# A change to a kernel

A Trainium2 kernel in raw Bass. Each change is traced through the code before it is run; then its result is given, and at the end why.

## The inputs

From the reference program:

~~~python
kernel_name = 'mk_adj_ffn_d2_adj_r2_1c24be'
~~~

The reference program's inputs, by name, type and shape:

~~~text
x: float32 [4096, 128]
adj: float32 [4096, 4096]
L0_gnn_W_in1: float32 [128, 256]
L0_gnn_b_in1: float32 [256]
L0_gnn_W_out1: float32 [256, 256]
L0_gnn_b_out1: float32 [256]
L0_gnn_W_self1: float32 [128, 256]
L0_gnn_b_self1: float32 [256]
L0_gnn_g1: float32 [256]
L0_gnn_be1: float32 [256]
L0_gnn_W_in2: float32 [256, 128]
L0_gnn_b_in2: float32 [128]
L0_gnn_W_out2: float32 [128, 128]
L0_gnn_b_out2: float32 [128]
L0_gnn_W_self2: float32 [256, 128]
L0_gnn_b_self2: float32 [128]
L0_gnn_g2: float32 [128]
L0_gnn_be2: float32 [128]
L0_ffn_gate_w: float32 [128, 8]
L0_ffn_gate_b: float32 [8]
L0_ffn_w1: float32 [8, 128, 512]
L0_ffn_b1: float32 [8, 512]
L0_ffn_w2: float32 [8, 512, 128]
L0_ffn_b2: float32 [8, 128]
L1_gnn_W: float32 [128]
L1_ffn_route_id: int32 [64]
L1_ffn_Wi: float32 [256, 128]
L1_ffn_bi: float32 [256]
L1_ffn_Wr: float32 [2, 16, 256, 256]
L1_ffn_br: float32 [2, 16, 256]
L1_ffn_Ws: float32 [2, 1, 256, 256]
L1_ffn_bs: float32 [2, 1, 256]
L1_ffn_Wo: float32 [128, 256]
L1_ffn_bo: float32 [128]
~~~

## The kernel

This version passes the check below. Parts that the changes do not touch are left out, as marked.

~~~python
from contextlib import ExitStack
import concourse.bass as bass
from concourse import mybir
F32 = mybir.dt.float32
BF16 = mybir.dt.bfloat16
I8 = mybir.dt.int8
I32 = mybir.dt.int32
U32 = mybir.dt.uint32
ALU = mybir.AluOpType
ACT = mybir.ActivationFunctionType
AX = mybir.AxisListType
ds = bass.ds
P = 128
N = 4096
D = 128
DH = 256
NT = N // P
BT = 4
BW = BT * P
NB = N // BW
HT = NT // 2
# ... lines 22 to 27 left out
CAP = -(-5 * N // (4 * E1))
# ... lines 29 to 39 left out
SEG = N // 64
SB = BW // SEG
KH = DH // P
L2 = 2
SH = SB // 2
NG = L2 * SB // SH
# ... lines 46 to 59 left out
def build(nc, A, out):
    ctx = ExitStack()
    with ctx:
# ... lines 63 to 66 left out
        def sem(name):
            return ctx.enter_context(nc.semaphore(name))
# ... lines 69 to 71 left out
        w_d = nc.dram_tensor("w_d", [L2 * E2, P, KH * DH], F32).ap()
        ring = [[sb(f"ring{s}{h}", [P, HALF]) for h in range(2)] for s in range(2)]
        S = sb("S", [P, NT * D])
        U = sb("U", [P, NT * D])
        R = sb("R", [P, NT * D])
        ident = sb("ident", [P, P])
# ... lines 78 to 80 left out
        W = sb("W", [P, 2 * DH + KH * 2 * D])
        W_io = W[:, 0:DH]
        W_s1 = W[:, DH:2 * DH]
        W_us = W[:, 2 * DH:].rearrange("p (k c) -> p k c", k=KH, c=2 * D)
        w_s = W[:, 0:L2 * KH * DH]
# ... lines 86 to 115 left out
        at = 7 * BW + BT * ROW
# ... lines 117 to 130 left out
        at = 0
# ... lines 132 to 137 left out
        at = 7 * BW
# ... lines 139 to 156 left out
        b_r = part(at + KH, L2 * KH * E2)
        at += KH + L2 * KH * E2
        b_s = part(at, L2 * KH)
        w_g = part(at + L2 * KH, 1)
        at += L2 * KH + 1
        route_sb = part(at, N // SEG)[0:1].bitcast(I32)
        assert at + N // SEG <= WORK
        F2_INPUTS = [(w_i, "WiT"), (w_o, "WoT"), (b_o, "bo_bc"), (b_i, "bi"), (b_r, "br"), (b_s, "bs"),
                     (w_g, "gnn_W"), (route_sb[:, :], "route")]
        oT, x3_even, hn3, hT3, ob = [part(BW * i, BW) for i in range(5)]
# ... lines 167 to 172 left out
        wst = [ring[0][1][:, KH * DH * i:KH * DH * (i + 1)] for i in range(L2 * SB)]
        SLICE = 4
        NS = L2 * E2 // SLICE
        def slice_of(i):
            l, c = i // (NS // L2), i % (NS // L2)
            return ring[0][l][:, c * SLICE * KH * DH:(c + 1) * SLICE * KH * DH].rearrange("p (e n) -> p e n", e=SLICE, n=KH * DH)
        STORED = ((), (), (0,), (1,), (2, 3), (4,), (5, 6), (7,))
        HC = D // 2
        NQ = NT // 2
        QP = NQ // 4
        SW = BW // 2
        tf = [ring[0][0][:, NQ * HC * i:NQ * HC * (i + 1)] for i in range(4)]
        T1, T2, T3, T4n = [v.rearrange("p (q c) -> p q c", q=NQ, c=HC) for v in tf]
        def form_buffer(v):
            return v.rearrange("p (q c) -> p q c", q=QP, c=SW)
        at = 4 * NQ * HC
        S1 = [form_buffer(ring[0][0][:, at + QP * SW * i:at + QP * SW * (i + 1)]) for i in range(2)]
        at += 2 * QP * SW
        S2 = [form_buffer(ring[0][0][:, at + QP * SW * i:at + QP * SW * (i + 1)]) for i in range(2)]
        at = KH * BW + 2 * BW
# ... lines 193 to 200 stand in the diff
        rows_of = S.rearrange("p (q j d c) -> p q j d c", q=NQ, j=2, d=2, c=HC)
        B11, B12, B21, B22 = rows_of[:, :, 0, 0, :], rows_of[:, :, 0, 1, :], rows_of[:, :, 1, 0, :], rows_of[:, :, 1, 1, :]
        SPLIT = range(1, NB)
        def quarters_done(b, qq):
            return 3 + (b - 1) * 4 + qq + 1
        def group_rows(g, m):
            at = m * BW + g * SH % SB * SEG
            return (h_b, h_a)[g * SH // SB][:, at:at + SH * SEG]
        HW = BW // 2
        H2 = BT // 2
        def turned(k, g, pair, m):
            if k == NB:
                return (T, PA)[g % 2][m][:, pair * P:(pair + 1) * P]
            return T[g % 2][:, (pair * KH + m) * P:(pair * KH + m + 1) * P]
        h_last = ring[1][0][:, 0:KH * BW]
        b_last = small[:, 48:48 + L2 * KH * SB].rearrange("p (lm s) -> p lm s", lm=L2 * KH, s=SB)
        raw = [U[:, KH * BW + BW * i:KH * BW + BW * (i + 1)] for i in range(2)]
        mv3 = e_rows[0][:, 0:2 * NT]
        rstd3, nm3, ve3 = [e_rows[0][:, NT * i:NT * (i + 1)] for i in range(2, 5)]
        def tiles(ap, n=BT, w=D):
# ... lines 221 to 247 left out
        PA = [pb(f"PA{i}", [P, BW]) for i in range(2)]
        SR = pb("SR", [P, BW])
        SM = pb("SM", [P, BW])
        T = [pb(f"T{i}", [P, BW]) for i in range(2)]
        O = [pb(f"O{i}", [P, BW]) for i in range(2)]
        HB = [PA[0], PA[1], SR, SM]
        LB = [SR, SM, O[0], O[1]]
        YB = [O[0], O[1], T[0]]
# ... lines 256 to 322 left out
        s_ein = [sem(f"s_ein{i}") for i in range(2)]
        s_xTp = sem("s_xTp")
        s_xT = sem("s_xT")
        s_h1 = sem("s_h1")
        s_hm = sem("s_hm")
        s_yp = sem("s_yp")
        s_ye = sem("s_ye")
        s_y = sem("s_y")
        s_sc2 = [sem(f"s_sc2{i}") for i in range(2)]
        s_wts3 = sem("s_wts3")
        s_yin = [sem(f"s_yin{c}") for c in range(len(CHUNKS))]
        s_mv3 = sem("s_mv3")
        s_rstd3 = sem("s_rstd3")
        s_pow3 = sem("s_pow3")
        s_hid = sem("s_hid")
        s_hid2 = sem("s_hid2")
        s_quart3 = sem("s_quart3")
        s_agg3 = sem("s_agg3")
        s_tform = sem("s_tform")
        s_form = sem("s_form")
# ... lines 343 to 349 stand in the diff
        s_mv4 = sem("s_mv4")
        s_rstd4 = sem("s_rstd4")
        s_hn3 = sem("s_hn3")
        s_hn3p = sem("s_hn3p")
        s_hT3 = sem("s_hT3")
        s_h0p = sem("s_h0p")
        s_h0 = sem("s_h0")
        s_wself = sem("s_wself")
        s_pre = sem("s_pre")
        s_wkept = sem("s_wkept")
        s_wg = [sem(f"s_wg{g}") for g in range(NG)]
        s_wu = sem("s_wu")
        s_l = sem("s_l")
        s_lv = sem("s_lv")
        s_bl = sem("s_bl")
        s_la = sem("s_la")
        s_rc = sem("s_rc")
        s_rt = sem("s_rt")
        s_last = [sem(f"s_last{h}") for h in range(2)]
        s_fin = sem("s_fin")
# ... lines 370 to 385 left out
        def cols_of(k):
            return slice(blk(k) * BW, (blk(k) + 1) * BW)
        ticks = {nc.sync: sem("tick_sp"), nc.scalar: sem("tick_act"), nc.gpsimd: sem("tick_pool"), nc.vector: sem("tick_dve")}
        def alone(eng):
            eng.sem_inc(ticks[eng], 1)
# ... lines 391 to 401 left out
        def _(sp):
# ... lines 403 to 519 left out
            def load_group(k, g):
                if k > 1:
                    sp.wait_ge(s_wu, (k - 2) * (L2 * SB) + (g + 1) * SH)
                    alone(sp)
                for n in range(g * SH, (g + 1) * SH):
                    l, s = n // SB, n % SB
                    e = sp.value_load(route_sb[0:1, ds((k - 1) * SB + s, 1)], min_val=0, max_val=E2 - 1)
                    sp.dma_start(wst[n], w_d[ds(e + l * E2, 1)].rearrange("o p n -> (o p) n")).then_inc(s_wg[g], 16)
            def refill3(b, q):
# ... lines 529 to 532 left out
                else:
                    sp.wait_ge(s_agg3, 1)
# ... lines 535 to 564 left out
        def _(act):
            def check(k, q):
# ... lines 567 to 574 left out
                for col in range(q * NC // 2, (q + 1) * NC // 2):
                    src = ring[slot][col // NC][:, col % NC * CW:(col % NC + 1) * CW]
                    act.drain()
                    last = nc.scalar.activation(junk, src, ACT.Gelu, scale=GELU_SCALE, accum_out=csum[slot][:, col:col + 1])
                if q == 3:
                    last.then_inc(s_cnt, 1)
            def evac_hT(k):
                act.wait_ge(s_hTp, k + 1)
                nc.scalar.copy(hT[k % 2], T[0][:, :]).then_inc(s_hT, 1)
            def normalise(k):
                act.wait_ge(s_rstd, k + 1)
                alone(act)
                for t in range(BT):
                    zt = z1[:, t * DH:(t + 1) * DH]
                    last = nc.scalar.activation(zt, zt, ACT.Identity, bias=nm[:, t:t + 1], scale=rstd[:, t:t + 1])
                last.then_inc(s_z, 1)
            def relu_h1(k):
# ... lines 592 to 594 left out
                for f in range(KH):
                    last = nc.scalar.activation(h1T[:, f * BW:(f + 1) * BW], T[f][:, :], ACT.Relu,
                                                bias=gb1[:, KH + f:KH + f + 1], scale=gb1[:, f:f + 1])
# ... lines 598 to 612 left out
            def step2(k, slot, rnd, prev, nxt):
# ... lines 614 to 617 left out
                nc.scalar.copy(p2T, PA[1 - slot][:, :]).then_inc(s_p2, 1)
                act.wait_ge(s_hn2p, k)
                nc.scalar.copy(hnT, T[1][:, :]).then_inc(s_hn2T, 1)
                if k == NB:
                    act.wait_ge(s_shift, 1)
                    for t in range(BT):
                        at = (NB - 1) * BW + t * D
                        last = nc.scalar.activation(rows[:, t * ROW:t * ROW + D], S[:, at:at + D], ACT.Identity,
                                                    bias=placed[:, BT + t:BT + t + 1], scale=rstd[:, t:t + 1])
# ... lines 627 to 630 left out
            def expert(e, par):
                act.wait_ge(s_xTp, e + 1)
                nc.scalar.copy(e_xT[:, 0:BW], T[0][:, :])
                nc.scalar.copy(e_xT[:, BW:CAP], T[1][:, 0:CAP - BW]).then_inc(s_xT, 1)
# ... lines 635 to 652 left out
            for c, (lo, hi) in enumerate(CHUNKS):
                if c >= FIRST:
                    act.wait_ge(s_rstd3, c + 1)
                    alone(act)
                    for t in range(lo, hi):
                        last = nc.scalar.activation(S[:, t * D:(t + 1) * D], R[:, t * D:(t + 1) * D], ACT.Identity,
                                                    bias=nm3[:, t:t + 1], scale=rstd3[:, t:t + 1])
                    last.then_inc(s_hid2, 1)
            def last_inputs():
                for h in range(2):
                    act.wait_ge(s_hn3p, NB + h)
                    nc.scalar.copy(hT3[:, h * HW:(h + 1) * HW], T[h][:, h * HW:(h + 1) * HW]).then_inc(s_hT3, 1)
                for h in range(2):
                    act.wait_ge(s_h0p, NB + h)
                    for m in range(KH):
                        last = nc.scalar.activation(h_last[:, m * BW + h * HW:m * BW + (h + 1) * HW], O[h][:, m * HW:(m + 1) * HW],
# ... lines 669 to 675 left out
            def scaled_sum(k):
                act.wait_ge(s_agg3, k)
                act.wait_ge(s_oTt, k)
                nc.scalar.activation(oT, PA[1][:, :], ACT.Copy, scale=w_g[:, 0:1]).then_inc(s_oT, 1)
            def step3(k, slot, rnd, prev, nxt):
                if not prev:
                    for s in range(SB):
                        e = act.value_load(route_sb[0:1, ds((NB - 1) * SB + s, 1)], min_val=0, max_val=E2 - 1)
                        last = nc.scalar.copy(b_last[:, :, s:s + 1], b_r.rearrange("p (lm e) -> p lm e", lm=L2 * KH, e=E2)[:, :, ds(e, 1)])
                    last.then_inc(s_bl, 1)
                    return
                if k == NB:
                    last_inputs()
                    return
                if k == 1:
                    scaled_sum(1)
                act.wait_ge(s_hn3p, k)
                nc.scalar.copy(hT3, T[1][:, :]).then_inc(s_hT3, 1)
                act.wait_ge(s_h0p, k)
                for m in range(KH):
                    last = nc.scalar.activation(h_a[:, m * BW:(m + 1) * BW], O[m][:, :], ACT.Relu, bias=b_i[:, m:m + 1])
                last.then_inc(s_h0, 1)
                for n in range(L2 * SB):
                    l, s = n // SB, n % SB
# ... lines 700 to 708 stand in the diff
                        alone(act)
                    for m in range(KH):
                        src = turned(k, n // SH, s % SH // 2, m)[:, s % 2 * SEG:(s % 2 + 1) * SEG]
                        last = nc.scalar.activation(dst[:, m * BW + s * SEG:m * BW + (s + 1) * SEG], src, ACT.Relu,
                                                    bias=b_r[:, ds(e + (l * KH + m) * E2, 1)])
                    if s % SH == SH - 1:
                        last.then_inc(s_l, 1)
            peeled(act, step3, lambda k: step3(k, 0, 0, True, False))
            act.wait_ge(s_out, NB + 2)
            alone(act)
            store_half(act, 1)
        @block.gpsimd
        def _(pool):
            nc.gpsimd.memset(ident[:, :], 0.0)
            nc.gpsimd.memset(onesb[:, :], 1.0)
            nc.gpsimd.memset(ones[:, :], 1.0)
            nc.gpsimd.memset(neg_half[:, 0:8], -0.5)
            pool.drain()
            nc.gpsimd.affine_select(out=ident[:, :], in_=ident[:, :], compare_op=ALU.not_equal, fill=1.0, base=0,
# ... lines 728 to 745 left out
            nc.gpsimd.affine_select(out=minus, in_=ident[:, :], compare_op=ALU.not_equal, fill=-1.0, base=-LAST,
                                    pattern=[[0, P]], channel_multiplier=1)
            pool.drain()
            nc.gpsimd.tensor_copy(identb, ident[:, :])
# ... lines 750 to 755 left out
            def moments(k):
# ... lines 757 to 763 left out
                nc.gpsimd.tensor_tensor(nm, nm, rstd[:, 0:BT], ALU.mult).then_inc(s_rstd, 1)
            def own_T2(k):
# ... lines 766 to 768 left out
                nc.gpsimd.tensor_tensor(tiles(own), tiles(U[:, at]), ne[:, blk(k) * BT:(blk(k) + 1) * BT].unsqueeze(2).to_broadcast([P, BT, D]), ALU.mult)
# ... lines 770 to 806 left out
            for c, (lo, hi) in enumerate(CHUNKS):
# ... lines 808 to 812 left out
                else:
# ... lines 814 to 816 left out
                    nc.gpsimd.tensor_tensor(nm3[:, lo:hi], nm3[:, lo:hi], rstd3[:, lo:hi], ALU.mult).then_inc(s_rstd3, 1)
# ... lines 818 to 831 left out
            for h in range(2):
                some = slice(h * H2, (h + 1) * H2)
                inv_sqrt(H2, mv8[:, some, 1], s_mv4, NB + h, s_rstd4, first_power + NB + h, ve[:, some], rstd[:, some])
# ... lines 835 to 837 left out
        def _(dve):
# ... lines 839 to 852 left out
            def normalise_x(c):
                dve.wait_ge(s_rstd0, c + 1)
                alone(dve)
                for t in range(*XPARTS[c]):
                    tile = S[:, t * D:t * D + LAST]
                    last = nc.vector.tensor_scalar(tile, tile, mv0[:, 2 * t:2 * t + 1], rstd0[:, t:t + 1], ALU.subtract, ALU.mult)
# ... lines 859 to 875 left out
            def mask_block(slot, th, tmp):
                for h in range(2):
                    with dve.Fori(0, HT) as t:
# ... lines 879 to 881 left out
                        nc.vector.tensor_tensor(piece, piece, tmp, ALU.mult)
                        dve.drain()
            def verdict(k):
# ... lines 885 to 897 left out
                nc.vector.tensor_tensor(tiles(empties), identb.unsqueeze(1).to_broadcast([P, BT, P]), nn.unsqueeze(2).to_broadcast([P, BT, P]),
                                        ALU.mult).then_inc(s_diag, 1)
# ... lines 900 to 916 left out
            def masked_products(k):
                nc.vector.tensor_scalar(fix_acc, aT, sel, None, ALU.mult)
                dve.drain()
                row_of_sums(fix_acc)
                nc.vector.tensor_scalar(thr, fix_acc, EPS, THRESH, ALU.add, ALU.mult)
# ... lines 922 to 924 left out
                with dve.Fori(0, D) as d:
                    nc.vector.memset(fix_acc, 0.0)
                    dve.drain()
                    for h in range(2):
                        with dve.Fori(0, HT) as t:
                            nc.vector.scalar_tensor_tensor(fix_acc, ring[slot_of(k)][h][:, ds(t * BW, BW)],
                                                           S[:, ds(t * D + d + h * HT * D, 1)], fix_acc, ALU.mult, ALU.add)
                            dve.drain()
                    row_of_sums(fix_acc)
                    nc.vector.scalar_tensor_tensor(aT, fix_acc, ident[:, ds(d, 1)], aT, ALU.mult, ALU.add)
# ... lines 935 to 953 left out
            def scales(k):
                slot = k % 2
                tb = slice(blk(k) * BT, (blk(k) + 1) * BT)
# ... lines 957 to 960 left out
                nc.vector.tensor_tensor(ws_, ms, rs_, ALU.mult)
# ... lines 962 to 966 left out
                nc.vector.tensor_tensor(rb[:, tb], rs_, rw_, ALU.mult)
                dve.drain()
                nc.vector.tensor_tensor(rbp[slot], rb[:, tb], nn, ALU.mult)
                dve.drain()
                nc.vector.tensor_tensor(rbp[slot], rbp[slot], ne[:, tb], ALU.add)
            def self_rows(k):
                for u in range(2):
                    dve.wait_ge(s_self, k * 2 + u + 1)
                    alone(dve)
                    some = slice(u * 2 * DH, (u + 1) * 2 * DH)
                    nc.vector.tensor_copy(z1[:, some], O[u][:, :]).then_inc(s_zpre, 1)
                dve.drain()
            def out_tiles(k):
                for t in range(BT):
# ... lines 981 to 984 left out
                    nc.vector.scalar_tensor_tensor(zt, O[t // 2][:, t % 2 * DH:(t % 2 + 1) * DH], rbp[k % 2][:, t:t + 1], zt,
                                                   ALU.mult, ALU.add).then_inc(s_o1u, 1)
                dve.drain()
            def moments(k):
                stats(lambda t: z1[:, t * DH:(t + 1) * DH], BT)
                dve.drain()
                nc.vector.tensor_scalar(nm, mv8[:, 0:BT, 0], -1.0, None, ALU.mult).then_inc(s_mv, 1)
            def layer2_inputs(k):
                dve.drain()
                for u in range(2):
# ... lines 995 to 997 left out
                    cols = slice(blk(k) * BW + u * 2 * D, blk(k) * BW + (u + 1) * 2 * D)
# ... lines 999 to 1004 left out
            def aggregate(k):
                dve.wait_ge(s_agg, k + 1)
                alone(dve)
                nc.vector.tensor_copy(aT, PA[k % 2][:, :]).then_inc(s_raw, 1)
            def empty_rows(k):
                dve.wait_ge(s_hT, k + 1)
                alone(dve)
                nc.vector.tensor_tensor(pA, SR[:, :], hT[k % 2], ALU.mult)
# ... lines 1013 to 1070 left out
            def normed_rows(x1, tiles_of):
                for t in tiles_of:
                    nc.vector.tensor_scalar(rows[:, t * ROW:t * ROW + D], x1[t], mv8[:, t, 0:1], rstd[:, t:t + 1], ALU.subtract, ALU.mult)
            def add_branch(k):
# ... lines 1075 to 1079 left out
                for t in range(BT):
                    c = slice(t * D, (t + 1) * D)
                    last = nc.vector.scalar_tensor_tensor(o2[:, c], T[0][:, c], rb4[:, t:t + 1], R[:, ds(j * BW + t * D, D)], ALU.mult, ALU.add)
# ... lines 1083 to 1086 left out
                for t in range(BT):
                    nc.vector.scalar_tensor_tensor(ot[t], ot[t], mv8[:, t, 0:1], g2, ALU.subtract, ALU.mult)
                dve.drain()
                lnorm_scale(k, 0)
                for t in range(BT):
                    nc.vector.scalar_tensor_tensor(ot[t], ot[t], rstd[:, t:t + 1], be2, ALU.mult, ALU.add)
# ... lines 1093 to 1098 left out
            def route(k):
# ... lines 1100 to 1105 left out
                nc.vector.tensor_tensor(e3(shift), bct(gsum), bce(mv8[:, 0:BT, 0]), ALU.mult)
                nc.vector.tensor_copy(rows3[:, :, D + 1], tok)
                if k == NB:
                    nc.vector.tensor_scalar(placed[:, 0:BT], mv8[:, 0:BT, 0], -1.0, None, ALU.mult)
                dve.drain()
                lnorm_scale(k, 1)
                nc.vector.tensor_tensor(e3(shift), e3(shift), bce(rstd[:, 0:BT]), ALU.mult)
                if k == NB:
                    nc.vector.tensor_tensor(placed[:, BT:2 * BT], placed[:, 0:BT], rstd[:, 0:BT], ALU.mult).then_inc(s_shift, 1)
# ... lines 1115 to 1120 left out
                nc.vector.tensor_tensor(e3(lg), e3(SR[:, 0:BT * E1]), bce(rstd[:, 0:BT]), ALU.mult)
# ... lines 1122 to 1130 left out
                nc.vector.tensor_tensor(sc, sc, w8, ALU.mult)
# ... lines 1132 to 1137 left out
                nc.vector.tensor_tensor(cw, ends, oh, ALU.mult)
# ... lines 1139 to 1149 left out
                nc.vector.tensor_tensor(cw, cw, oh, ALU.mult)
# ... lines 1151 to 1155 left out
                nc.vector.scalar_tensor_tensor(idx, over, NOWHERE, slot_f, ALU.mult, ALU.add).then_inc(s_idx, 1)
# ... lines 1157 to 1173 left out
            def self_weights():
                dve.wait_ge(s_wself, 16)
                alone(dve)
                for l in range(L2):
                    for kk in range(KH):
                        diag = w_s[:, (l * KH + kk) * DH + kk * P:(l * KH + kk) * DH + (kk + 1) * P]
                        nc.vector.tensor_tensor(diag, diag, ident[:, :], ALU.add)
# ... lines 1181 to 1191 left out
            nc.vector.memset(small[:, 16:20], 0.0).then_inc(s_oT, 2)
            nc.vector.memset(small[:, 20:24], 0.0).then_inc(s_oTt, 1)
# ... lines 1194 to 1198 left out
            def expert(e, par, rnd):
# ... lines 1200 to 1205 left out
                def scale(n):
                    for q in range(*parts_of(e)[n]):
                        yq = e_y[par][:, q * D:(q + 1) * D]
                        nc.vector.tensor_scalar(yq, yq, e_tags[par][:, q, 0:1], None, ALU.mult)
                    dve.drain()
                def finite(n):
                    lo, hi = parts_of(e)[n]
                    y, odd, lim, sub = [v[:, lo * D:hi * D] for v in (e_y[par], e_odd, e_lim, e_sub)]
                    nc.vector.tensor_scalar(odd, y, 0.0, 0.0, ALU.mult, ALU.not_equal)
                    nc.vector.tensor_scalar(lim, y, BIG, -BIG, ALU.min, ALU.max)
                    dve.drain()
                    nc.vector.scalar_tensor_tensor(sub, y, INF, lim, ALU.is_le, ALU.mult)
# ... lines 1218 to 1226 left out
                if e == E1 - 2:
                    read(0)
                    dve.drain()
                    scale(0)
# ... lines 1231 to 1233 left out
                    scale(1)
                    finite(1)
                elif e < E1 - 1:
                    read(0)
                    dve.drain()
                    scale(0)
                    read(1).then_inc(s_ye, 1)
                    finite(0)
                    scale(1)
                    finite(1)
                else:
                    for n in range(len(LPARTS)):
                        read(n)
                        dve.drain()
                        scale(n)
                        finite(n)
            def add_self(i):
                l = i // (NS // L2)
# ... lines 1252 to 1267 left out
            for l in range(L2):
# ... lines 1269 to 1272 left out
            def add_y(c):
                cols = slice(CHUNKS[c][0] * D, CHUNKS[c][1] * D)
                dve.wait_ge(s_yin[c], 16)
                nc.vector.tensor_tensor(R[:, cols], R[:, cols], S[:, cols], ALU.add)
            def moments_y(c):
# ... lines 1278 to 1287 left out
                if c >= FIRST:
                    last = nc.vector.tensor_scalar(nm3[:, lo:hi], tiles(mv3, NT, 2)[:, lo:hi, 0], -1.0, None, ALU.mult)
# ... lines 1290 to 1292 left out
            for c in range(1, len(CHUNKS)):
                moments_y(c)
                if c == FIRST:
                    for first in range(FIRST):
                        dve.wait_ge(s_rstd3, first + 1)
                        alone(dve)
                        for t in range(*CHUNKS[first]):
                            tc = slice(t * D, (t + 1) * D)
                            last = nc.vector.tensor_scalar(S[:, tc], R[:, tc], mv3[:, 2 * t:2 * t + 1], rstd3[:, t:t + 1], ALU.subtract, ALU.mult)
                        last.then_inc(s_hid, 1)
            def raw_rows(k, g):
                dve.wait_ge(s_wu, (k - 1) * (L2 * SB) + (g + 1) * SH)
                alone(dve)
                if g >= 2:
                    dve.wait_ge(s_rt, (k - 1) * NG + g - 1)
                    alone(dve)
                nc.vector.tensor_copy(raw[g % 2], LB[g][:, :]).then_inc(s_rc, 1)
            def relu_rows(k, g):
                l, s = g * SH // SB, g * SH % SB
                dve.wait_ge(s_rt, (k - 1) * NG + g + 1)
                alone(dve)
                for m in range(KH):
                    src = (T, PA)[g % 2][m][:, 0:SH * SEG]
                    bias = b_last[:, l * KH + m, s:s + SH].unsqueeze(2).to_broadcast([P, SH, SEG])
                    add = nc.vector.tensor_tensor(tiles(group_rows(g, m), SH, SEG), tiles(src, SH, SEG), bias, ALU.add)
                    if m == 0:
                        add.then_inc(s_la, 1)
                dve.drain()
                rows = group_rows(g, KH - 1)
# ... lines 1322 to 1332 stand in the diff
                    alone(dve)
                    nc.vector.tensor_tensor(x3[:, at], O[h][:, at], R[:, ds((NB - 1) * BW + h * HW, HW)], ALU.add)
                    dve.drain()
                    stats(lambda t: x3[:, t * D:(t + 1) * D], (h + 1) * H2, h * H2).then_inc(s_mv4, 1)
                for h in range(2):
                    dve.wait_ge(s_rstd4, NB + h)
                    alone(dve)
                    for t in range(h * H2, (h + 1) * H2):
                        c = slice(t * D, (t + 1) * D)
                        last = nc.vector.tensor_scalar(hn3[:, c], x3[:, c], mv8[:, t, 0:1], rstd[:, t:t + 1], ALU.subtract, ALU.mult)
                    last.then_inc(s_hn3, 1)
                out_rows3(NB - 1)
                dve.wait_ge(s_bl, 1)
                alone(dve)
                for l in range(L2):
                    for g in (2 * l, 2 * l + 1):
                        raw_rows(NB, g)
# ... lines 1350 to 1359 stand in the diff
                alone(dve)
                nc.vector.tensor_tensor(T1, B12, B11, ALU.subtract)
                nc.vector.tensor_tensor(T3, B22, B12, ALU.subtract)
                dve.drain()
                nc.vector.tensor_tensor(T2, B22, T1, ALU.subtract)
                dve.drain()
                nc.vector.tensor_tensor(T4n, B21, T2, ALU.subtract).then_inc(s_tform, 1)
            def sum_forms(b, qq):
                c = (b - 1) * 4 + qq
                q11, q12, q21, q22 = parts(qq)
                dve.wait_ge(s_ring[1][qq], b * 16 + 128)
                alone(dve)
                if c >= 2:
                    dve.wait_ge(s_quart3, 3 + c - 1)
                    alone(dve)
                nc.vector.tensor_tensor(S1[c % 2], q21, q22, ALU.add).then_inc(s_form, 1)
            def cross_forms(b, qq):
                q11, q12, q21, q22 = parts(qq)
                nc.vector.tensor_tensor(q21, q11, q21, ALU.subtract).then_inc(s_form, 1)
                dve.drain()
            def second_forms(b, qq):
                c = (b - 1) * 4 + qq
                q11, q12, q21, q22 = parts(qq)
                nc.vector.tensor_tensor(S2[c % 2], S1[c % 2], q11, ALU.subtract).then_inc(s_form, 1)
                dve.drain()
            def third_forms(b, qq):
                c = (b - 1) * 4 + qq
                q11, q12, q21, q22 = parts(qq)
                nc.vector.tensor_tensor(S4[c % 2], q12, S2[c % 2], ALU.subtract).then_inc(s_form, 1)
# ... lines 1389 to 1400 stand in the diff
                alone(dve)
                nc.vector.tensor_tensor(x3, T[0][:, :], R[:, ds((k - 1) * BW, BW)], ALU.add).then_inc(s_x3, 1)
                dve.drain()
                stats(lambda t: x3[:, t * D:(t + 1) * D], BT).then_inc(s_mv4, 1)
            def normed(k):
                x3 = x3_of(k)
                dve.wait_ge(s_rstd4, k)
                alone(dve)
                for t in range(BT):
                    c = slice(t * D, (t + 1) * D)
                    last = nc.vector.tensor_scalar(hn3[:, c], x3[:, c], mv8[:, t, 0:1], rstd[:, t:t + 1], ALU.subtract, ALU.mult)
                last.then_inc(s_hn3, 1)
            def out_rows3(k):
                dve.wait_ge(s_x3b, k)
                alone(dve)
                if k > 1:
                    dve.wait_ge(s_stored, (k - 1) * 16)
                    alone(dve)
                dve.wait_ge(s_fin, k)
                alone(dve)
                nc.vector.tensor_tensor(ob, (PA[0] if k == NB - 1 else SR)[:, :], x3_of(k), ALU.add).then_inc(s_out, 1)
                dve.drain()
            def split_step(k):
# ... lines 1424 to 1426 left out
                cross_forms(k, 1)
                second_forms(k, 1)
                third_forms(k, 1)
                aggregate_rows(k)
                if k > 1:
                    out_rows3(k - 1)
                normed(k)
                sum_forms(k, 2)
                cross_forms(k, 2)
                second_forms(k, 2)
                third_forms(k, 2)
                sum_forms(k, 3)
                cross_forms(k, 3)
                second_forms(k, 3)
                raw_rows(k, 0)
                third_forms(k, 3)
                raw_rows(k, 1)
                if k + 1 in SPLIT:
                    sum_forms(k + 1, 0)
                    cross_forms(k + 1, 0)
# ... lines 1447 to 1452 stand in the diff
                    third_forms(k + 1, 0)
            row_forms()
            sum_forms(1, 0)
            cross_forms(1, 0)
            second_forms(1, 0)
            third_forms(1, 0)
            for k in SPLIT:
                split_step(k)
            add_outer(NB - 1)
            last_hn3()
            dve.wait_ge(s_x3b, NB)
            alone(dve)
            dve.wait_ge(s_stored, (NB - 1) * 16)
            alone(dve)
            for h in range(2):
                at = slice(h * BW // 2, (h + 1) * BW // 2)
                dve.wait_ge(s_fin, NB + h)
                alone(dve)
                nc.vector.tensor_tensor(ob[:, at], T[h][:, at], x3_of(NB)[:, at], ALU.add).then_inc(s_out, 1)
            dve.drain()
        @block.tensor
        def _(pe):
# ... lines 1475 to 1484 left out
            def keep_warm(n, moving, bank):
                for _ in range(n):
                    nc.tensor.matmul(bank[:, :], ident[:, :], moving, start=True, stop=True)
# ... lines 1488 to 1498 left out
            def products(X, slot, lo, hi, s_quarter, order=range(NT), bank=None):
                out_T = PA[slot if bank is None else bank]
                for n in range(lo, hi):
                    t = order[n]
                    mm = nc.tensor.matmul(out_T[:, :], X[:, t * D:(t + 1) * D], ring[slot][t // HT][:, (t % HT) * BW:(t % HT + 1) * BW],
                                          start=n == 0, stop=n == NT - 1)
                    if n % QT == QT - 1 and n < NT - 1:
                        mm.then_inc(s_quarter, 1)
                return mm
            def products1(k, lo, hi):
                slot = slot_of(k)
                for t in range(lo, hi):
# ... lines 1511 to 1520 left out
                    mm = nc.tensor.matmul(PA[k % 2][:, :], S[:, t * D:(t + 1) * D], ring[slot][t // HT][:, (t % HT) * BW:(t % HT + 1) * BW],
                                          start=t == 0, stop=t == NT - 1)
                return mm
            def self_rows(k):
                pe.wait_ge(s_wready, 1)
                pe.wait_ge(s_hT, k + 1)
                for t in range(BT):
                    if k > 0 and t % 2 == 0:
                        pe.wait_ge(s_u2u, (k - 1) * 2 + t // 2 + 1)
                    mm = nc.tensor.matmul(O[t // 2][:, t % 2 * DH:(t % 2 + 1) * DH], hT[k % 2][:, t * P:(t + 1) * P], W_s1, start=True, stop=True)
                    if t % 2 == 1:
                        mm.then_inc(s_self, 1)
# ... lines 1533 to 1538 left out
            def turn_h(k):
# ... lines 1540 to 1543 left out
                for t in range(BT):
                    at = blk(k) * BW + t * P
                    last = nc.tensor.transpose(T[0][:, t * P:(t + 1) * P], S[:, at:at + P], ident[:, :])
                last.then_inc(s_hTp, 1)
            def turn_z(k):
                pe.wait_ge(s_z, k + 1)
                pe.wait_ge(s_hT, min(k + 2, NB))
                for f in range(KH):
                    for t in range(BT):
                        last = nc.tensor.transpose(T[f][:, t * P:(t + 1) * P], z1[:, t * DH + f * P:t * DH + (f + 1) * P], ident[:, :])
                last.then_inc(s_zT, 1)
            def layer2_products(k):
                pe.wait_ge(s_h1T, k + 1)
                for t in range(BT):
# ... lines 1558 to 1560 left out
                    for f in range(KH):
                        mm = nc.tensor.matmul(o, h1T[:, f * BW + t * P:f * BW + (t + 1) * P], W_us[:, f, :], start=f == 0, stop=f == KH - 1)
                    if t % 2 == 1:
                        mm.then_inc(s_u2, 1)
# ... lines 1565 to 1576 left out
            for _ in range(WARM):
                nc.tensor.matmul(PA[1][:, 0:P], ident[:, :], ident[:, :], start=True, stop=True)
# ... lines 1579 to 1581 left out
            def tail_a(k):
                pe.wait_ge(s_p2, k + 2)
                pe.wait_ge(s_t2u, k)
                for t in range(BT):
                    last = nc.tensor.transpose(T[0][:, t * P:(t + 1) * P], p2T[:, t * P:(t + 1) * P], ident[:, :])
                last.then_inc(s_t2, 1)
            def tail_b(k):
                pe.wait_ge(s_x1, k + 1)
                for t in range(BT):
                    at = (k - 1) * BW + t * P
                    last = nc.tensor.transpose(T[1][:, t * P:(t + 1) * P], S[:, at:at + P], ident[:, :])
# ... lines 1593 to 1636 left out
            def last2(k):
                tail_a(k)
                keep_warm(6, S[:, 0:BW], PA[0])
                tail_b(k)
                tail_c(k)
                keep_warm(1, S[:, 0:BW], PA[0])
                tail_d(k)
            peeled(pe, step2, last2)
            def turn_rows(par, rnd):
                pe.wait_ge(s_rin[par], rnd * 16 + 16)
                xr = e_rows[par]
                for q in range(CT):
                    bank, c = (T[0], q) if q < BT else (T[1], 0)
                    last = nc.tensor.transpose(bank[:, c * P:(c + 1) * P], xr[:, q * ROW:q * ROW + D], ident[:, :])
                last.then_inc(s_xTp, 1)
            def expert(e, par, rnd, more):
# ... lines 1653 to 1666 left out
                for bank, (lo, hi) in zip(O, EPARTS):
                    for q in range(lo, hi):
                        c = q - lo
                        for f in range(FK):
                            mm = nc.tensor.matmul(bank[:, c * D:(c + 1) * D], e_hm[:, f * CAP + q * P:f * CAP + (q + 1) * P],
                                                  e_w2[par][:, f * D:(f + 1) * D], start=f == 0, stop=f == FK - 1)
                    mm.then_inc(s_yp, 1)
            def last_expert(e, par):
# ... lines 1675 to 1681 left out
                def second(n):
# ... lines 1683 to 1686 left out
                    for q in range(lo, hi):
                        c = q - lo
                        for f in range(FK):
                            mm = nc.tensor.matmul(YB[n][:, c * D:(c + 1) * D], e_hm[:, f * CAP + q * P:f * CAP + (q + 1) * P],
                                                  e_w2[par][:, f * D:(f + 1) * D], start=f == 0, stop=f == FK - 1)
                    mm.then_inc(s_yp, 1)
# ... lines 1693 to 1699 left out
                keep_warm(10, ring[1][0][:, 0:BW], PA[0])
            keep_warm(12, S[:, 0:BW], PA[0])
# ... lines 1702 to 1705 left out
            keep_warm(2, ring[1][0][:, 0:BW], PA[0])
            def products3(k, bank, lo, hi):
                for t in range(lo, hi):
# ... lines 1709 to 1716 left out
                    mm = nc.tensor.matmul(PA[bank][:, :], S[:, t * D:(t + 1) * D], ring[1][t // HT][:, (t % HT) * BW:(t % HT + 1) * BW],
                                          start=t == 0, stop=t == NT - 1)
                    if t % QT == QT - 1 and t < NT - 1:
                        mm.then_inc(s_quart3, 1)
                return mm
            def pair(bank, cols, low, low_in, high, high_in, start=False):
                nc.tensor.matmul(bank[0:HC, cols], low, low_in, start=start, stop=False, skip_group_check=True)
                return nc.tensor.matmul(bank[HC:P, cols], high, high_in, start=start, stop=False, skip_group_check=True)
            def first_pairs(k, qq, lo=0, hi=QP):
# ... lines 1726 to 1728 left out
                for q in range(lo, hi):
                    pair(PA[0], slice(0, SW), B11[:, qq * QP + q, :], q11[:, q, :], T2[:, qq * QP + q, :], S2[c % 2][:, q, :],
                         start=qq == 0 and q == 0)
            def cross_pairs(k, qq):
                c = (k - 1) * 4 + qq
                s3 = parts(qq)[2]
                pe.wait_ge(s_form, 4 * c + 2)
                for q in range(0, QP, 2):
                    mm = pair(PA[0], slice(SW, BW), T3[:, qq * QP + q, :], s3[:, q, :], T3[:, qq * QP + q + 1, :], s3[:, q + 1, :])
                if qq == 3:
                    mm.then_inc(s_cross, 1)
            def right_pairs(k, qq, lo=0, hi=QP):
                c = (k - 1) * 4 + qq
                q22 = parts(qq)[3]
                if qq == 0:
                    pe.wait_ge(s_oT, k + 2)
                pe.wait_ge(s_form, 4 * c + 1)
                for q in range(lo, hi):
                    pair(PA[1], slice(SW, BW), T4n[:, qq * QP + q, :], q22[:, q, :], T1[:, qq * QP + q, :], S1[c % 2][:, q, :],
                         start=qq == 0 and q == 0)
            def left_pairs(k, qq, lo=0, hi=QP):
                c = (k - 1) * 4 + qq
                q12 = parts(qq)[1]
                pe.wait_ge(s_form, 4 * c + 4)
                for q in range(lo, hi):
# ... lines 1754 to 1768 stand in the diff
                    last = nc.tensor.transpose(O[h][:, t * P:(t + 1) * P], oT[:, t * P:(t + 1) * P], ident[:, :])
                last.then_inc(s_oTt, 1)
            def turn_hn3_half(h):
                pe.wait_ge(s_hn3, NB + h)
                pe.wait_ge(s_l, (NB - 1) * NG - 1 + h)
                for t in range(h * H2, (h + 1) * H2):
                    last = nc.tensor.transpose(T[h][:, t * P:(t + 1) * P], hn3[:, t * P:(t + 1) * P], ident[:, :])
                last.then_inc(s_hn3p, 1)
            def h0_half(h):
                pe.wait_ge(s_hT3, NB + h)
                for m in range(KH):
                    last = nc.tensor.matmul(O[h][:, m * HW:(m + 1) * HW], w_i[:, m * P:(m + 1) * P], hT3[:, h * HW:(h + 1) * HW], start=True, stop=True)
                last.then_inc(s_h0p, 1)
            def turn_sum(k):
                pe.wait_ge(s_oT, k + 2)
                if k > 1:
                    pe.wait_ge(s_l, (k - 1) * NG - 1)
                for t in range(BT):
                    last = nc.tensor.transpose(T[0][:, t * P:(t + 1) * P], oT[:, t * P:(t + 1) * P], ident[:, :])
                last.then_inc(s_oTt, 1)
            def turn_hn3(k):
                pe.wait_ge(s_hn3, k)
                for t in range(BT):
                    last = nc.tensor.transpose(T[1][:, t * P:(t + 1) * P], hn3[:, t * P:(t + 1) * P], ident[:, :])
                last.then_inc(s_hn3p, 1)
            def h0(k):
                pe.wait_ge(s_hT3, k)
                for m in range(KH):
                    for h in range(2):
                        at = m * P + h * HC
                        last = nc.tensor.matmul(O[m][h * HC:(h + 1) * HC, :], w_i[:, at:at + HC], hT3, start=True, stop=True)
                last.then_inc(s_h0p, 1)
            def routed(k, g):
                l, half = g * SH // SB, g % (SB // SH)
# ... lines 1803 to 1808 left out
                if l == 1:
                    pe.wait_ge(s_l, (k - 1) * NG + g - SB // SH + 1)
                    if k == NB:
                        pe.wait_ge(s_lv, g - SB // SH + 1)
                pe.wait_ge(s_wg[g], 16 * SH * k)
                for pair in range(SH // 2):
                    s0 = half * SH + 2 * pair
                    n0 = l * SB + s0
                    for kk in range(KH):
                        for c in range(2):
                            s = s0 + c
                            mm = nc.tensor.matmul(LB[g][c * SEG:(c + 1) * SEG, pair * DH:(pair + 1) * DH],
                                                  src[:, kk * BW + s * SEG:kk * BW + (s + 1) * SEG],
                                                  wst[n0 + c][:, kk * DH:(kk + 1) * DH], start=kk == 0, stop=kk == KH - 1)
                            if kk == KH - 1:
                                mm.then_inc(s_wu, 1)
            def turn_routed(k, g):
                pe.wait_ge(s_rc, (k - 1) * NG + g + 1)
                for c in range(SH // 2 * KH):
                    last = nc.tensor.transpose(turned(k, g, c // KH, c % KH), raw[g % 2][:, c * P:(c + 1) * P], ident[:, :])
                last.then_inc(s_rt, 1)
            def out_proj(k):
                if k < NB:
                    pe.wait_ge(s_l, k * NG)
                for t in range(BT):
                    if k == NB and t % 2 == 0:
                        pe.wait_ge(s_l, (k - 1) * NG + 3 + t // 2)
                        pe.wait_ge(s_lv, 3 + t // 2)
                    for kk in range(KH):
                        for h in range(2):
                            at = kk * BW + t * P + h * HC
                            mm = nc.tensor.matmul((T[t // 2] if k == NB else PA[0] if k == NB - 1 else SR)[h * HC:(h + 1) * HC, t * D:(t + 1) * D], h_a[:, at:at + HC],
                                                  w_o[:, kk * D:(kk + 1) * D], start=kk == 0, stop=kk == KH - 1)
                    if t == BT - 1 or k == NB and t == 1:
                        mm.then_inc(s_fin, 1)
            def layer(k, l):
                routed(k, 2 * l)
                routed(k, 2 * l + 1)
            def split_block(k):
                pe.wait_ge(s_tform, 1)
# ... lines 1849 to 1856 stand in the diff
                if k > 1:
                    out_proj(k - 1)
                left_pairs(k, 0)
                right_pairs(k, 1)
                first_pairs(k, 1)
                turn_hn3(k)
                cross_pairs(k, 1)
                left_pairs(k, 1, 0, 2)
                h0(k)
                left_pairs(k, 1, 2)
                right_pairs(k, 2)
                layer(k, 0)
                first_pairs(k, 2)
                turn_routed(k, 0)
                turn_routed(k, 1)
                cross_pairs(k, 2)
                left_pairs(k, 2)
                first_pairs(k, 3)
                cross_pairs(k, 3)
                layer(k, 1)
                right_pairs(k, 3)
                if k == NB - 1:
                    left_pairs(k, 3)
                turn_routed(k, 2)
                turn_routed(k, 3)
# ... lines 1882 to 1888 stand in the diff
                turn_hn3_half(0)
                keep_warm(1, S[:, 0:BW], PA[1])
                turn_hn3_half(1)
                h0_half(0)
                h0_half(1)
                out_proj(NB - 1)
                layer(k, 0)
                turn_routed(k, 0)
                turn_routed(k, 1)
                layer(k, 1)
                turn_routed(k, 2)
                turn_routed(k, 3)
                out_proj(k)
            pe.wait_ge(s_oT, 1)
            products3(0, 1, 0, NT).then_inc(s_agg3, 1)
            for k in SPLIT:
                split_block(k)
            last3(NB)
def kernel(**inputs):
    import numpy as _np
# ... lines 1909 to 1916 left out
    def by_part(W):
        return W.reshape(-1, P, W.shape[1]).transpose(1, 0, 2)
    def rep(v):
        return _np.broadcast_to(v.reshape(-1, P).T[:, :, None], (P, v.size // P, P)).reshape(P, -1)
    L = {
# ... lines 1922 to 1945 left out
        "Wr": g["L1_ffn_Wr"].reshape(L2, E2, DH, KH, P).transpose(0, 4, 1, 3, 2).reshape(L2, P, E2 * KH * DH),
        "br": g["L1_ffn_br"].reshape(L2, E2, KH, P).transpose(3, 0, 2, 1).reshape(P, L2 * KH * E2),
        "WsT": g["L1_ffn_Ws"].reshape(L2, DH, KH, P).transpose(3, 0, 2, 1).reshape(P, L2 * KH * DH),
        "bs": g["L1_ffn_bs"].reshape(L2, KH, P).transpose(2, 0, 1).reshape(P, L2 * KH),
# ... lines 1950 to 1962 left out
~~~

## The check

Each version is built for the chip and then run in the instruction-level simulator with its race detector on. The run must end, and the outputs must be finite and agree with the reference within bounds. A version can fail by a data race, a semaphore race, a deadlock, NaN or inf, wrong values, a read of memory that it has not written, or a refusal by the build. The simulator fills memory that was never written with NaN and refuses most reads of bytes that still belong to an earlier tile.

## Change 1, to the kernel above

~~~diff
--- before.py
+++ after.py
@@ -193,8 +193,8 @@
         S4 = [form_buffer(U[:, at + QP * SW * i:at + QP * SW * (i + 1)]) for i in range(2)]
         Eh = W[:, 0:SW]
         Fh = W[:, SW:2 * SW]
-        sel_all = W[:, 2 * SW:2 * SW + P]
-        sel_low = W[:, 2 * SW + P:2 * SW + 2 * P]
+        Fx = W[:, 2 * SW:3 * SW]
+        Ex = W[:, 3 * SW:4 * SW]
         def parts(qq):
             v = ring[1][qq // 2][:, qq % 2 * QUART:(qq % 2 + 1) * QUART].rearrange("p (q j i c) -> p q j i c", q=QP, j=2, i=2, c=SW)
             return v[:, :, 0, 0, :], v[:, :, 1, 0, :], v[:, :, 0, 1, :], v[:, :, 1, 1, :]
@@ -343,7 +343,8 @@
         s_cross = sem("s_cross")
         s_e = sem("s_e")
         s_f = sem("s_f")
-        s_ef = sem("s_ef")
+        s_fx = sem("s_fx")
+        s_g = sem("s_g")
         s_oT = sem("s_oT")
         s_oTt = sem("s_oTt")
         s_x3 = sem("s_x3")
@@ -700,9 +701,12 @@
                     dst = (h_b, h_a)[l]
                     if n == SB and k in SPLIT:
                         act.wait_ge(s_cross, k)
-                        nc.scalar.copy(Eh, PA[0][:, 0:SW]).then_inc(s_e, 1)
-                    if n == L2 * SB - SH // 2 and k + 1 < NB:
-                        scaled_sum(k + 1)
+                        nc.scalar.activation(Eh, PA[0][:, 0:SW], ACT.Copy, scale=w_g[:, 0:1])
+                        nc.scalar.activation(Ex[HC:P, :], PA[0][0:HC, 0:SW], ACT.Copy, scale=w_g[0:HC, 0:1]).then_inc(s_e, 1)
+                        act.wait_ge(s_f, k)
+                        alone(act)
+                        nc.scalar.copy(Fx[0:HC, :], Fh[HC:P, :])
+                        nc.scalar.copy(Fx[HC:P, :], Fh[0:HC, :]).then_inc(s_fx, 1)
                     e = act.value_load(route_sb[0:1, ds((k - 1) * SB + s, 1)], min_val=0, max_val=E2 - 1)
                     if s % SH == 0:
                         act.wait_ge(s_rt, (k - 1) * NG + n // SH + 1)
@@ -1322,11 +1326,6 @@
                 nc.vector.tensor_scalar(rows, rows, 0.0, None, ALU.max).then_inc(s_lv, 1)
             def last_hn3():
                 x3 = x3_of(NB)
-                dve.wait_ge(s_agg3, NB)
-                alone(dve)
-                for h in range(2):
-                    at = slice(h * HW, (h + 1) * HW)
-                    nc.vector.tensor_scalar(oT[:, at], PA[1][:, at], w_g[:, 0:1], None, ALU.mult).then_inc(s_oT, 1)
                 for h in range(2):
                     at = slice(h * HW, (h + 1) * HW)
                     dve.wait_ge(s_oTt, NB + 1 + h)
@@ -1350,10 +1349,6 @@
                     for g in (2 * l, 2 * l + 1):
                         relu_rows(NB, g)
             def row_forms():
-                nc.vector.tensor_tensor(sel_all[:, 0:HC], ident[:, 0:HC], ident[:, HC:P], ALU.add)
-                nc.vector.tensor_tensor(sel_all[:, HC:P], ident[:, 0:HC], ident[:, HC:P], ALU.add)
-                nc.vector.tensor_copy(sel_low[:, 0:HC], ident[:, 0:HC])
-                nc.vector.tensor_tensor(sel_low[:, HC:P], ident[:, 0:HC], ident[:, HC:P], ALU.add)
                 dve.wait_ge(s_wkept, 16 * NS)
                 alone(dve)
                 dve.wait_ge(s_hid2, len(CHUNKS) - FIRST)
@@ -1389,12 +1384,28 @@
             def add_cross(b):
                 dve.wait_ge(s_e, b)
                 alone(dve)
-                nc.vector.tensor_tensor(Fh, PA[0][:, SW:BW], Eh, ALU.add).then_inc(s_f, 1)
+                nc.vector.scalar_tensor_tensor(Fh, PA[0][:, SW:BW], w_g[:, 0:1], Eh, ALU.mult, ALU.add).then_inc(s_f, 1)
+                nc.vector.tensor_tensor(Eh[HC:P, :], Eh[HC:P, :], Ex[HC:P, :], ALU.add)
+                dve.drain()
+            def both_halves(b):
+                dve.wait_ge(s_fx, b)
+                alone(dve)
+                nc.vector.tensor_tensor(Fh, Fh, Fx, ALU.add).then_inc(s_g, 1)
                 dve.drain()
             def add_outer(b):
                 dve.wait_ge(s_quart3, quarters_done(b, 3))
                 alone(dve)
-                nc.vector.tensor_tensor(Eh[HC:P, :], PA[1][HC:P, SW:BW], Eh[HC:P, :], ALU.add).then_inc(s_ef, 1)
+                nc.vector.scalar_tensor_tensor(Eh[HC:P, :], PA[1][HC:P, SW:BW], w_g[HC:P, 0:1], Eh[HC:P, :], ALU.mult, ALU.add)
+                if b < NB - 1:
+                    nc.vector.scalar_tensor_tensor(oT[:, SW:BW], PA[1][:, SW:BW], w_g[:, 0:1], Fh, ALU.mult, ALU.add)
+                    dve.drain()
+                    dve.wait_ge(s_oTt, b + 1)
+                    alone(dve)
+                    nc.vector.scalar_tensor_tensor(oT[:, 0:SW], PA[1][:, 0:SW], w_g[:, 0:1], Eh, ALU.mult, ALU.add).then_inc(s_oT, 1)
+                else:
+                    dve.drain()
+                    for half, some in ((Eh, slice(0, SW)), (Fh, slice(SW, BW))):
+                        nc.vector.scalar_tensor_tensor(oT[:, some], PA[1][:, some], w_g[:, 0:1], half, ALU.mult, ALU.add).then_inc(s_oT, 1)
             def aggregate_rows(k):
                 x3 = x3_of(k)
                 dve.wait_ge(s_oTt, k + 1)
@@ -1447,6 +1458,7 @@
                 add_cross(k)
                 if k + 1 in SPLIT:
                     second_forms(k + 1, 0)
+                both_halves(k)
                 raw_rows(k, 2)
                 raw_rows(k, 3)
                 if k + 1 in SPLIT:
@@ -1754,15 +1766,6 @@
                     mm = pair(PA[1], slice(0, SW), B21[:, qq * QP + q, :], q12[:, q, :], B22[:, qq * QP + q, :], S4[c % 2][:, q, :])
                 if hi == QP:
                     mm.then_inc(s_quart3, 1)
-            def select(b):
-                pe.wait_ge(s_ef, b)
-                for h in range(2):
-                    some = slice(h * HC, (h + 1) * HC)
-                    nc.tensor.matmul(PA[1][some, SW:BW], sel_all[:, some], Fh, start=False, stop=True, skip_group_check=True)
-                for h in range(2):
-                    some = slice(h * HC, (h + 1) * HC)
-                    mm = nc.tensor.matmul(PA[1][some, 0:SW], sel_low[:, some], Eh, start=False, stop=True, skip_group_check=True)
-                mm.then_inc(s_agg3, 1)
             def turn_sum_half(h):
                 pe.wait_ge(s_oT, NB + 2 + h)
                 for t in range(h * H2, (h + 1) * H2):
@@ -1849,8 +1852,6 @@
                 if k > 1:
                     pe.wait_ge(s_f, k - 1)
                 first_pairs(k, 0)
-                if k > 1:
-                    select(k - 1)
                 cross_pairs(k, 0)
                 right_pairs(k, 0)
                 turn_sum(k)
@@ -1882,7 +1883,6 @@
                 if k < NB - 1:
                     left_pairs(k, 3)
             def last3(k):
-                select(NB - 1)
                 turn_sum_half(0)
                 turn_sum_half(1)
                 keep_warm(3, S[:, 0:BW], PA[1])
~~~

### Trace

1. The diff, hunk by hunk.
- `sel_all`/`sel_low` become `Fx` = W[:, 512:768] and `Ex` = W[:, 768:1024].
- `s_ef` goes; `s_fx` and `s_g` come.
- ACT at `n == SB`: scaled copies of PA[0] left into `Eh` and `Ex[HC:P]`, inc `s_e`; waits `s_f`; copies `Fh` half-swapped into `Fx`, inc `s_fx`. `scaled_sum(k + 1)` goes.
- `last_hn3` loses the oT write and the `s_agg3` wait.
- `row_forms` loses the selector writes.
- `add_cross` scales by `w_g` and adds `Ex` to the upper `Eh`; `both_halves` is new; `add_outer` now writes oT and increments `s_oT`.
- `split_step` calls `both_halves(k)`.
- PE loses `select` and both its calls, with its `s_agg3` increments.

2. Sizes. BW=512, SW=256, HC=64, SEG=64, SB=8, SH=4, NG=4, NB=8. W has 2·256 + 2·2·128 = 1024 columns; `Ex` ends at 4·256 = 1024. It fits exactly.

3. Earlier users of W[:, 512:1024]: `w_s` covers 1024 columns. `row_forms` still waits `s_wkept` and then yields `s_tform`. PE waits `s_tform`, later increments `s_cross`, and ACT writes `Eh`, `Ex`, `Fx` only after `act.wait_ge(s_cross, k)`. The old contents are finished with by then.

4. Arithmetic. PA[0] left holds P1 = B11·q11 (low) and P6 = T2·S2 (high). PA[0] right holds two partial sums Xl, Xh of T3·s3. PA[1] left holds B21·q12 and B22·S4; PA[1] right holds T4n·q22 and P5 = T1·S1.
Old: Fh = (Xl+P1, Xh+P6), upper Eh = P6+P5. `sel_all` adds Xl+P1+Xh+P6 to both right halves; `sel_low` adds P1 to low left and P1+P6+P5 to high left; everything is then scaled by `w_g`.
New: Eh = (wP1, wP6), Ex high = wP1, Fh = w·PA[0] right + Eh. Then upper Eh = w(P6+P1), and `both_halves` makes both halves of Fh the sum of the two. `add_outer` adds w·P5 to upper Eh. oT right = w·PA[1] right + Fh; oT left = w·PA[1] left + Eh. The terms match.

5. Question: does scaling before the cross-half move change the result? P1 is scaled by `w_g[0:HC]` and ends in partitions 64 to 127; Fh halves cross likewise. The result is equal only if `w_g` has the same value in partitions p and p+64. `w_g` is one column loaded from "gnn_W"; the line that lays it out is left out. This stays open; a scalar graph weight replicated over the partitions fits a [P,1] load.

6. Operand legality. `Ex[HC:P, :]` from `PA[0][0:HC, 0:SW]`: 64 partitions, input start 0, output start 64, scale start 0 like the input. The Trainium skill's model of Vector instructions tracks input and output quadrants separately; for ScalarE it does not say. Starts at 0 and 64 are quadrant starts, and an operand takes its own start from dim 0. On DVE, `Eh[HC:P]` + `Ex[HC:P]` both start in quadrant 2, so the two-SBUF-input hazard named in the Trainium skill's VectorE page does not arise; `Fh` + `Fx` both start in 0. Each `scalar_tensor_tensor` has one PSUM tensor and one SBUF tensor, with `w_g` on the same start as the SBUF tensor. That keeps the rule of at most one PSUM tensor input.

7. ACT and DVE handshake, k=1. ACT issues Eh, then Ex with inc `s_e`=1; ScalarE is strict FIFO, so the inc follows both. DVE `add_cross(1)` waits 1, writes Fh with `s_f`=1, then rewrites upper Eh. Fh's operation reads Eh earlier in the queue; the same write-after-read without drain occurs where `cross_forms` overwrites q21 after `sum_forms` read it, and DVE does not start the next op before its pipe empties. ACT reads only Fh after `s_f`, so no overlap with the Eh rewrite. `s_fx`=1 follows both Fx copies; `both_halves(1)` waits 1 and rewrites Fh after ACT's reads. For k=4 and k=7 the values are 4 and 7; every k in SPLIT calls both sides once.

8. Is there a cycle? ACT at n=8 now waits `s_f`, from `add_cross(k)`. Before that DVE needs `raw_rows(k, 0..1)` (`s_wu` from `layer(k, 0)`), the k+1 forms (`s_quart3` 4k+2, met by `left_pairs(k, 2)`) and `s_e`, already posted. PE's `layer(k, 1)` needs `s_l` of groups 0 and 1, incremented before n=8. ACT's next wait, `s_rt` for group 2, depended on `raw_rows(k, 2)`, which already stood behind `add_cross`. `both_halves` before `raw_rows(k, 2)` waits only for ACT copies that need `s_f`. No cycle appears. SP's refill order is partly left out, but the forms for k+1 stood before `add_cross` already.

9. `s_oT` values. Memset gives 2 and `scaled_sum(1)` 3. `add_outer(b)` for b=1..6 gives 3+b: 4 at b=1, 9 at b=6. `turn_sum(k)` and `right_pairs(k, 0)` wait k+2: 3, 4, ..., 9. `add_outer(7)` increments twice: 10 and 11, and `turn_sum_half` waits 10 and 11. The first covers columns 0:256, which is Eh's half, written first. Counts agree. The engine change, ACT to DVE, is ordered through PE and `s_quart3`.

10. Suspicion: oT right is written before `dve.wait_ge(s_oTt, b + 1)`. For b=1, PE `turn_sum(1)` reads oT. `add_outer(1)` first waits `s_quart3` for `left_pairs(1, 3)`, issued after `turn_sum(1)`; the Trainium skill states that matmuls complete in program order, and a transpose is a matmul. DVE's own `aggregate_rows(1)` also waited `s_oTt` ≥ 2. The later wait is redundant, so no race. For b=7 the wait in `aggregate_rows(7)` gives 8.

11. PA[0]. `first_pairs(k, 0)` waits `s_f` ≥ k-1, after DVE's read, itself after both ACT reads through `s_e`. ACT's two reads precede DVE's, so no collision in the bank.

12. PA[1]. `add_outer(b)` reads after `left_pairs(b, 3)`, the last PA[1] write: `right_pairs(k, 3)` comes earlier in both orders. The next write, `right_pairs(b+1, 0)`, waits `s_oT` b+3, posted by the last read. At the end, `keep_warm(3, S[:, 0:BW], PA[1])` follows `turn_sum_half(1)`, which waits 11. `turn_routed(7, 2..3)` uses T, not PA. The bank is quiet during the reads.

13. Removing `select` removes the `stop=True` on PA[1]. `last_mm` has no effect on data; PA[0] is already read after pairs with only `stop=False`, and `out_proj(7)` starts on it. No refusal follows.

14. DVE read-after-write. Upper Eh in `add_cross` is followed by a drain; upper Eh in `add_outer` has a drain before the oT left read in both branches; Fh has a drain in `both_halves`. Next block's ACT writes to Eh/Fx wait `s_cross` k+1, which needs `cross_forms(k+1, 3)`, behind drains after `add_outer(k)`. The call site of `add_outer(k - 1)` is in omitted lines 1424-1426, but PE's `right_pairs(k, 0)` needs its increment before `s_cross` k can occur.

15. Removed waits. `s_agg3` now reaches 1; its printed waits are `refill3` and `scaled_sum(1)`, both for 1. `w_g` on DVE is first read after `s_e`, posted by ACT, which read `w_g` already in `scaled_sum(1)`. `s_g` has no printed waiter and needs none.

16. Weighing. No fault follows from the printed lines. The one open point is step 5, wrong values if `w_g` differs between halves. The riskiest new access is the early oT right write, closed by `dve.wait_ge(s_quart3, quarters_done(b, 3))`. The forecast is that the version passes.

Verdict before the run: it passes the check (chance of passing: 79 in 100).

### Result

The version failed with a data race.

~~~text
RaceCondition: Single-core race (core 0)
WRITE(W) without proper synchronization with prior op READ(W) which is DVE instruction #1202, but this WRITE is only synchronized with DVE instructions through #1201.
Prior Instruction I-10350 : DVE TensorScalarPtr out=[dt.float32@W_set+256:[[1024, 128], [1, 256]]] in=[dt.float32@PA0_set+256:[[512, 128], [1, 256]], dt.float32@work_set+4442:[[5696, 128], [1, 1]], dt.float32@W_set:[[1024, 128], [1, 256]]] op0=AluOpType.mult reverse0=False op1=AluOpType.add reverse1=False apply_transpose=False is_tensor_scalar_addr=False is_scalar_tensor_tensor=True is_tensor_tensor_scan=False negate_second_output=False  update:S[s_f]++1
Current Instruction I-10351 : DVE TensorTensor out=[dt.float32@W_set+65536:[[1024, 64], [1, 256]]] in=[dt.float32@W_set+65536:[[1024, 64], [1, 256]], dt.float32@W_set+66304:[[1024, 64], [1, 256]]] op=AluOpType.add 
~~~

## Trying a fix

The prior instruction I-10350 is the Fh operation of `add_cross`. It writes W at column 256 and reads PA0 at column 256, `w_g`, and all 128 partitions of `Eh`. The current I-10351 writes W_set+65536, which is 64 · 1024, so `Eh[HC:P, :]`; its second input, 66304, is `Ex`, 768 columns further. The change put this partial rewrite directly behind the read. It is ordered with DVE only through #1201, while the read is #1202. Step 7 saw the pair and took queue order as enough; the check does not. `s_f` does not help, since DVE never waits on it. The rewrite needs the Fh operation completed first. A drain between the two supplies that and leaves the `s_f` increment where ACT needs it. The other printed rewrites of `Eh`, `Fh` and `oT` show no such pair.

~~~diff
--- before.py
+++ after.py
@@ -1386,4 +1386,5 @@
                 alone(dve)
                 nc.vector.scalar_tensor_tensor(Fh, PA[0][:, SW:BW], w_g[:, 0:1], Eh, ALU.mult, ALU.add).then_inc(s_f, 1)
+                dve.drain()
                 nc.vector.tensor_tensor(Eh[HC:P, :], Eh[HC:P, :], Ex[HC:P, :], ALU.add)
                 dve.drain()
~~~

The drain completes the read of `Eh` before its upper half is rewritten, so the reported pair is ordered. It adds no semaphore count, wait on another engine or space, hence no new deadlock. The remaining risk is a fault hidden behind the first one: the early write of `oT` right, the counts of `s_oT`, or a `w_g` that differs between the halves. The printed waits cover the first two, so passing is likely. Chance of passing: 85 in 100.

The patched version gave wrong values.

~~~text
output 0 (4096, 128): relative error 1.284e-01 (under 2e-2 is asked for); farthest at (3339, 31): -8.010042190551758 for -1.738264560699463
~~~

### A second try, on top of the first

The run shows that the first race is gone and that a value fault it hid now appears. Row 3339 is 6 · 512 + 267, so it uses `oT` column 267, in the right half that `add_outer(6)` writes. In `oT` the partition is the output feature, and `w_g` scales per partition. The change scales before data crosses halves: `Ex[HC:P, :]` takes `w_g[0:HC]`, and `Fx` swaps an already scaled `Fh`. Feature 31 thus receives products scaled for feature 95. The old code scaled after `select`. The left-out layout of `w_g` likely gives each feature its own weight, which is step 5's open condition. In this repair both crossings stay unscaled and the finished sum takes its own partition's weight, so it scales only in `add_outer`; one `w_g` choice at `Ex` would leave `Fx` wrong.

~~~diff
--- before.py
+++ after.py
@@ -702,6 +702,6 @@
                     if n == SB and k in SPLIT:
                         act.wait_ge(s_cross, k)
-                        nc.scalar.activation(Eh, PA[0][:, 0:SW], ACT.Copy, scale=w_g[:, 0:1])
-                        nc.scalar.activation(Ex[HC:P, :], PA[0][0:HC, 0:SW], ACT.Copy, scale=w_g[0:HC, 0:1]).then_inc(s_e, 1)
+                        nc.scalar.copy(Eh, PA[0][:, 0:SW])
+                        nc.scalar.copy(Ex[HC:P, :], PA[0][0:HC, 0:SW]).then_inc(s_e, 1)
                         act.wait_ge(s_f, k)
                         alone(act)
@@ -1385,5 +1385,5 @@
                 dve.wait_ge(s_e, b)
                 alone(dve)
-                nc.vector.scalar_tensor_tensor(Fh, PA[0][:, SW:BW], w_g[:, 0:1], Eh, ALU.mult, ALU.add).then_inc(s_f, 1)
+                nc.vector.tensor_tensor(Fh, PA[0][:, SW:BW], Eh, ALU.add).then_inc(s_f, 1)
                 dve.drain()
                 nc.vector.tensor_tensor(Eh[HC:P, :], Eh[HC:P, :], Ex[HC:P, :], ALU.add)
@@ -1397,15 +1397,19 @@
                 dve.wait_ge(s_quart3, quarters_done(b, 3))
                 alone(dve)
-                nc.vector.scalar_tensor_tensor(Eh[HC:P, :], PA[1][HC:P, SW:BW], w_g[HC:P, 0:1], Eh[HC:P, :], ALU.mult, ALU.add)
+                nc.vector.tensor_tensor(Eh[HC:P, :], PA[1][HC:P, SW:BW], Eh[HC:P, :], ALU.add)
                 if b < NB - 1:
-                    nc.vector.scalar_tensor_tensor(oT[:, SW:BW], PA[1][:, SW:BW], w_g[:, 0:1], Fh, ALU.mult, ALU.add)
+                    nc.vector.tensor_tensor(oT[:, SW:BW], PA[1][:, SW:BW], Fh, ALU.add)
                     dve.drain()
                     dve.wait_ge(s_oTt, b + 1)
                     alone(dve)
-                    nc.vector.scalar_tensor_tensor(oT[:, 0:SW], PA[1][:, 0:SW], w_g[:, 0:1], Eh, ALU.mult, ALU.add).then_inc(s_oT, 1)
+                    nc.vector.tensor_tensor(oT[:, 0:SW], PA[1][:, 0:SW], Eh, ALU.add)
+                    dve.drain()
+                    nc.vector.tensor_scalar(oT, oT, w_g[:, 0:1], None, ALU.mult).then_inc(s_oT, 1)
                 else:
                     dve.drain()
                     for half, some in ((Eh, slice(0, SW)), (Fh, slice(SW, BW))):
-                        nc.vector.scalar_tensor_tensor(oT[:, some], PA[1][:, some], w_g[:, 0:1], half, ALU.mult, ALU.add).then_inc(s_oT, 1)
+                        nc.vector.tensor_tensor(oT[:, some], PA[1][:, some], half, ALU.add)
+                        dve.drain()
+                        nc.vector.tensor_scalar(oT[:, some], oT[:, some], w_g[:, 0:1], None, ALU.mult).then_inc(s_oT, 1)
             def aggregate_rows(k):
                 x3 = x3_of(k)
~~~

Each finished sum is now scaled once, by its own partition's `w_g`, as before the change. Each new in-place scaling stands behind a drain, and `s_oT` keeps its counts, 4 to 9 and then 10 and 11. The increments follow the last reads of `PA[1]`, `Eh` and `Fh`. No space is added. The remaining risk is that the weight is uniform after all and left-out lines hold another cause; the crossing arithmetic otherwise agrees with `select`. Chance of passing: 87 in 100.

The patched version passed the check.

The passing run confirms scaling at the end together with the first drain; the patched version was not run on a chip. It cures the value fault, orders the pair that the checker reported and keeps `select` out. It gives up the scaling folded into ACT's copies and the fused adds, and takes a further DVE pass over `oT` instead. That the layout of `w_g` differs between halves was a guess at left-out lines, marked "likely"; the pass supports it without showing the layout. The drain alone was run in the first try; the hunks of the second patch were not tested apart from each other. One sentence of that try is too broad: in `add_outer(7)` the increment to 10 follows only the reads for the left half of `oT`, and the reads of `PA[1]` right and `Fh` come before the increment to 11. The next printed write to `PA[1]`, in `keep_warm`, follows the wait for 11.

## Why change 1 failed

Two rules decide the case. The checker did not take DVE queue order as enough between the whole read of `Eh` and the rewrite of its upper half; that rule comes from its message. Before the change, `add_cross` only read `Eh` and ended in a drain, and the rewrite came later, in `add_outer`.

The second rule is arithmetic. A weight that goes by output partition commutes with a move between partitions only where source and destination have the same weight. Before the change, the selector matmuls moved unscaled data, and `scaled_sum` and `last_hn3` applied `w_g` to the finished sums.

On a chip only the checker objects, as far as the Trainium skill's VectorE model goes. The `Fh` instruction's first SBUF input starts in quadrant 0, and the next instruction's inputs start in quadrant 2. The second is therefore "held" until every earlier Vector instruction has finished. That model has no vendor document behind it, and this pair was not run on a chip.

The trace in hindsight. Step 7 went wrong. It saw the pair and closed it with "DVE does not start the next op before its pipe empties" and with a likeness to `cross_forms` overwriting `q21`. The Trainium skill's VectorE page adds that an instruction not held starts earlier, so the general sentence was no proof.

The likeness was weak too. `sum_forms` reads `q21` and `cross_forms` writes it over the same partitions and pattern, while here a 128-partition read meets a write that starts at partition 64. Why the checker accepts the former is not shown; the matching pattern is a likely reason. Step 14 searched only read-after-write on DVE, so it missed this pair as well.

Step 5 named the exact condition for the second fault, then leaned towards "a scalar graph weight replicated over the partitions". Step 4's "The terms match" had dropped the partition from which each `w` was read. The wrong values after the drain, and the pass once the scaling followed the crossings, bear out the doubt. Step 16's "No fault follows from the printed lines" is false for the first fault; its one open point was the second.

Step 10's finding stands: `aggregate_rows(b)` had already waited for `s_oTt` at b+1, so that wait adds no order for the early write of `oT`.

To carry over. When an added DVE instruction overwrites part of what an earlier DVE instruction reads, above all from a different start partition, look for a drain or a wait between the two. For this checker, do not close write-after-read between two DVE instructions on queue order or on a pair of another shape. When a per-partition scale moves ahead of a move between partitions, write the partition index on each weight, and keep the scale after the move, or scale by the destination's weight, unless the weights are shown to be equal.
